# A change to a kernel

A Trainium2 kernel in raw Bass. Each change is traced through the code before it is run; then its result is given, and at the end why.

## The inputs

From the reference program:

~~~python
kernel_name = 'mk_xattn_ffn_d1_seqx_r4_2a9f97'
~~~

The reference program's inputs, by name, type and shape:

~~~text
x: float32 [4, 512, 512]
ctx_512: float32 [4, 512, 128]
L0_xattn_Wq: float32 [128, 128]
L0_xattn_Wk: float32 [128, 128]
L0_xattn_gamma_raw: float32 []
L0_ffn_router_w: float32 [8, 512]
L0_ffn_gate_w: float32 [8, 512, 352]
L0_ffn_up_w: float32 [8, 512, 352]
L0_ffn_down_w: float32 [8, 352, 512]
L0_ffn_s_gate_w: float32 [512, 704]
L0_ffn_s_gate_b: float32 [704]
L0_ffn_s_up_w: float32 [512, 704]
L0_ffn_s_up_b: float32 [704]
L0_ffn_s_down_w: float32 [704, 512]
L0_ffn_s_down_b: float32 [512]
~~~

## The kernel

This version passes the check below. Parts that the changes do not touch are left out, as marked.

~~~python
from contextlib import ExitStack
import concourse.bass as bass
from concourse import mybir
F32 = mybir.dt.float32
F16 = mybir.dt.float16
I32 = mybir.dt.int32
U32 = mybir.dt.uint32
ALU = mybir.AluOpType
ACT = mybir.ActivationFunctionType
AX = mybir.AxisListType
P = 128
NB, S, D = 4, 512, 512
TB = S // P
# ... lines 14 to 16 left out
KD = D // P
E, TOPK = 8, 2
I = 352
SI = 704
# ... lines 21 to 32 left out
XS, WS, HS = 16.0, 64.0, 4.0
XW = XS * WS
HW = HS * WS
DOWN_ROWS = [0, 128, I - P]
DOWN_ZERO = [0, 0, 2 * P - (I - P)]
SH_ROWS = [0, 128, 256, 384, 512, SI - P]
SH_TAIL = SI - 5 * P
SH_ZERO = [0, 0, 0, 0, 0, P - SH_TAIL]
DC, SC = len(DOWN_ROWS), len(SH_ROWS)
GU = 2 * I
GU_HI, GU_LO = 0, KD * GU
DN_HI, DN_LO = 2 * KD * GU, 2 * KD * GU + DC * D
EW = DN_LO + DC * D
SH = (E - 2) * EW
SG_HI, SG_LO = SH, SH + KD * 2 * SI
SD_HI, SD_LO = SH + 2 * KD * 2 * SI, SH + 2 * KD * 2 * SI + SC * D
# ... lines 49 to 59 left out
def weight_units():
    units = []
    for c in range(KD):
        g, u = 2 * c * SI, (2 * c + 1) * SI
        units.append(([("s_gate", None, c * P, 0, SI)], SG_HI + g, SG_LO + g, SI, 0))
        units.append(([("s_up", None, c * P, 5 * P, SH_TAIL), ("s_up", None, c * P, 0, 5 * P)], SG_HI + u, SG_LO + u, SI, 0))
    for q in range(SC):
        rows = [SH_ROWS[q]] if q < SC - 1 else [SI - SH_TAIL, SI - SH_TAIL]
        units.append(([("s_down", None, row, 0, D) for row in rows], SD_HI + q * D, SD_LO + q * D, D, SH_ZERO[q]))
    for r in range(E):
        b = r * EW
        for c in range(KD):
# ... lines 72 to 74 left out
    return units
UNITS = weight_units()
EARLY = 2 * KD
PER_EXPERT = KD + DC
RANKED = EARLY + SC
SECOND = RANKED + PER_EXPERT
LATE = RANKED + (E - 2) * PER_EXPERT
LAST = LATE + PER_EXPERT
def act_tiles(b):
    return MAX_ACT_TILES if b == 1 else 2
def counts_before(b):
    return PROBES * sum(act_tiles(i) for i in range(b))
SUMMED = 2
# ... lines 88 to 95 stand in the diff
BLOCK_UNITS = 2
AHEAD = sum(FIRST_AT) - PER_EXPERT
assert sum(FIRST_LOW) + 1 == PER_EXPERT
assert AHEAD + sum(SECOND_AT) + BLOCK_UNITS * HEAD_BLOCKS == len(UNITS) - SECOND
assert all(AHEAD + sum(SECOND_AT) + BLOCK_UNITS * min(4 * r - 1, HEAD_BLOCKS) >= PER_EXPERT * r for r in range(1, E))
def place_of(n):
    return (n - RANKED) % PLACES
def stage_counts():
    at, out = [0] * PLACES, []
    for n, (src, *_) in enumerate(UNITS):
        if n < RANKED:
            out.append(16 * len(src))
        else:
            at[place_of(n)] += 16 * len(src)
            out.append(at[place_of(n)])
    return out
STAGED = stage_counts()
def build(nc, x, ctx_in, wq, wk, gamma, router, gate, up, down, s_gate, s_gate_b, s_up, s_up_b, s_down, s_down_b,
# ... lines 114 to 117 left out
    def sem(name):
        return es.enter_context(nc.semaphore(name))
    def staged(n):
        cols = UNITS[n][3]
        if n < RANKED:
            at = 3 * EW + 2 * SI * n
            return W[:, at:at + 2 * cols].bitcast(F32), d_early[n]
        place = place_of(n)
        if place < 2:
            return stage[:, place, 0:cols], d_stage[place]
        return simf[:, (place - 2) * SI:(place - 2) * SI + cols], d_stage[place]
    dram = {"gate": gate, "up": up, "down": down, "s_gate": s_gate, "s_up": s_up, "s_down": s_down}
    W = sb("W", [P, E * EW], F16)
# ... lines 131 to 138 left out
    xT = sb("xT", [P, 2, KD, S], F16)
# ... lines 140 to 147 left out
    rwT = sb("rwT", [P, KD, 2 * E], F16)
# ... lines 149 to 179 left out
    zeros16 = ylast[:, 0, :].bitcast(F16)
    oneh = W[:, 3 * EW:3 * EW + 2 * NT * P].rearrange("p (a b) -> p a b", a=2 * NT)
    marks = W[:, 4 * EW:4 * EW + 4 * NT * BCOLS]
    valh, eqh = (marks[:, s * 2 * NT * BCOLS:(s + 1) * 2 * NT * BCOLS].rearrange("p (a b) -> p a b", a=2 * NT) for s in range(2))
    tail_hi, tail_lo = (W[:, at + (SC - 1) * D:at + SC * D] for at in (SD_HI, SD_LO))
    xrow = [rows_a, rows_b]
    xe = W[:, EW + TB * 2 * D:EW + TB * 4 * D].bitcast(F32).rearrange("p (t d) -> p t d", t=TB)
    xs = [xe, xb]
    ys = W[:, 2 * EW:2 * EW + TB * 2 * D].bitcast(F32).rearrange("p (t d) -> p t d", t=TB)
    sigB = W[:, 2 * EW + TB * 2 * D:2 * EW + TB * 2 * D + 4 * S].bitcast(F32).rearrange("p (t s) -> p t s", t=2)
# ... lines 190 to 194 left out
    xT2 = xT[:, :, :, :].rearrange("p s c t -> p (s c t)")[:, 0:4 * KD * P].rearrange("p (a s c t) -> p a s c t", a=2, s=2, c=KD)
# ... lines 196 to 248 left out
    bank = [es.enter_context(nc.psum_tensor(f"bank{i}", [P, 512], F32)) for i in range(8)]
    d_w = sem("d_w")
    d_in = sem("d_in")
    d_early = [sem(f"d_early{i}") for i in range(RANKED)]
# ... lines 253 to 275 left out
    s_xsum = sem("s_xsum")
    s_sigA = sem("s_sigA")
    s_A = sem("s_A")
    s_AT = sem("s_AT")
    s_x1 = sem("s_x1")
    s_var = sem("s_var")
    s_aff = sem("s_aff")
    s_xa = sem("s_xa")
    s_rstd = sem("s_rstd")
# ... lines 285 to 289 left out
    s_lg = sem("s_lg")
    s_lgc = sem("s_lgc")
    s_gu = sem("s_gu")
    s_sg = sem("s_sg")
    s_t2 = sem("s_t2")
    s_hhi = sem("s_hhi")
    s_hlo = sem("s_hlo")
    s_yps = sem("s_yps")
    s_y = sem("s_y")
    s_ehi = sem("s_ehi")
    s_key = sem("s_key")
    s_order = sem("s_order")
    s_whi = sem("s_whi")
# ... lines 303 to 308 stand in the diff
    s_nrm = sem("s_nrm")
    s_xhi = sem("s_xhi")
    s_x2hi = sem("s_x2hi")
    s_top2 = sem("s_top2")
    s_wt = sem("s_wt")
    s_sel = sem("s_sel")
    s_rank = sem("s_rank")
    s_oneh = sem("s_oneh")
    s_tabp = sem("s_tabp")
    s_route = sem("s_route")
    s_x2ps = sem("s_x2ps")
    s_x2 = sem("s_x2")
    s_gu2 = sem("s_gu2")
# ... lines 322 to 332 left out
    def normalised(b, t):
        if b == 0:
            return (s_xn, t + 1) if t < 2 else (s_xnD, t - 1)
# ... lines 336 to 339 left out
    def _(sp):
# ... lines 341 to 343 left out
        def load(n):
            place, loaded = staged(n)
            at = 0
            if n == RANKED - 1:
                for half, (name, _, row, col, cols) in enumerate(UNITS[n][0]):
                    sp.dma_start(place[half * SH_TAIL:(half + 1) * SH_TAIL, 0:cols], dram[name][row:row + SH_TAIL, :]).then_inc(loaded, 16)
                return
            for name, _, row, col, cols in UNITS[n][0]:
                sp.dma_start(place[:, at:at + cols], dram[name][row:row + P, col:col + cols]).then_inc(loaded, 16)
                at += cols
# ... lines 354 to 359 left out
        for n in range(EARLY):
# ... lines 361 to 365 left out
        for n, v in enumerate((s_gate_b, s_up_b)):
            for q in range(SC):
                if n == 0 and q == SC - 1:
                    sp.dma_start(bias[0:SH_TAIL, n, q:q + 1], v[5 * P:SI, :]).then_inc(d_in, 16)
                else:
                    sp.dma_start(bias[:, n, q:q + 1], v[SH_ROWS[q]:SH_ROWS[q] + P, :]).then_inc(d_in, 16)
        for n in range(EARLY, RANKED):
            load(n)
        def load_ranked(n, expert):
            last = n - PLACES
            if last >= RANKED:
                sp.wait_ge(s_wloD, lows_done(last + 1))
            place, loaded = staged(n)
            at = 0
            for name, _, row, _, cols in UNITS[n][0]:
                src = dram[name][bass.ds(expert, 1), row:row + P, :].rearrange("o p i -> p (o i)")
                sp.dma_start(place[:, at:at + cols], src).then_inc(loaded, 16)
                at += cols
# ... lines 384 to 405 left out
        for r in range(E):
            expert = sp.value_load(order[0:1, r:r + 1].bitcast(I32), min_val=0, max_val=E - 1)
            for n in range(RANKED + r * PER_EXPERT, RANKED + (r + 1) * PER_EXPERT):
# ... lines 409 to 414 left out
    def _(pool):
        chain = [0]
        def link(ins):
            chain[0] += 1
            ins.then_inc(s_pool, 1)
            pool.wait_ge(s_pool, chain[0])
        link(pool.memset(ident[:, :], 0.0))
        pool.affine_select(out=ident[:, :], in_=ident[:, :], compare_op=ALU.not_equal, fill=1.0, base=0,
                           pattern=[[-1, P]], channel_multiplier=1).then_inc(s_const, 1)
        pool.wait_ge(s_const, 1)
        pool.tensor_scalar(minus16[:, :], ident[:, :], -1.0 / WS, None, ALU.mult)
        pool.tensor_copy(ident16[:, :], ident[:, :]).then_inc(s_const, 1)
        pool.iota(rank8[:, :], [[1, 8]], base=1, channel_multiplier=0, allow_small_or_imprecise_dtypes=True).then_inc(s_const, 1)
        pool.memset(pw[:, 1, :], -0.5)
        for b in range(2):
            dve_tiles = TB - act_tiles(b)
            pool.memset(target[:, b, 0:dve_tiles], MIDDLE)
            last = pool.memset(target[:, b, dve_tiles:TB], 2 * MIDDLE - S)
        last.then_inc(s_const, 1)
        pool.wait_ge(s_const, 4)
        pool.memset(tail_lo[0:P - SH_TAIL, :], 0.0)
# ... lines 436 to 441 stand in the diff
        def add_shared(b, t, src):
            g = TB * b + t
            pool.wait_ge(s_y, g + 1)
            pool.wait_ge(d_x1, 16 * TB * (b + 1))
            pool.dma_start(out[g * P:(g + 1) * P, :], src, accum_op=ALU.add).then_inc(d_y[t], 16)
        def routing_constants():
            link(pool.memset(upper, 1.0))
            pool.memset(ones16, 1.0)
            pool.affine_select(out=upper, in_=upper, compare_op=ALU.is_gt, fill=0.0, base=0, pattern=[[1, P]],
                               channel_multiplier=-1).then_inc(s_const, 1)
            pool.wait_ge(s_A, NT)
            pool.iota(io8, [[1, E]], base=0, channel_multiplier=0, allow_small_or_imprecise_dtypes=True).then_inc(s_const, 1)
            pool.iota(k128, [[P, 16]], base=0, channel_multiplier=0, allow_small_or_imprecise_dtypes=True).then_inc(s_const, 1)
            pool.iota(iota, [[1, P]], base=0, channel_multiplier=0, allow_small_or_imprecise_dtypes=True).then_inc(s_const, 1)
            pool.iota(tokn.rearrange("p (g k) -> p g k", k=2), [[P, NT], [0, 2]], base=1, channel_multiplier=1, allow_small_or_imprecise_dtypes=True).then_inc(s_const, 1)
            pool.iota(dumf, [[0, 1]], base=DUMMY + 1, channel_multiplier=1, allow_small_or_imprecise_dtypes=True).then_inc(s_const, 1)
# ... lines 458 to 468 stand in the diff
                for t in range(TB):
                    add_shared(b - 1, t, ys[:, t, :])
        def gather(j, p):
            link2(pool.tensor_copy(gidx[:, p:p + 1], idx[:, bass.ds(j, 1)]), s_gi, j + 1)
            pool.indirect_dma_start(out=xrow[p][:, :], out_offset=None, in_=xn_dram,
                                    in_offset=bass.IndirectOffsetOnAxis(ap=gidx[:, p:p + 1], axis=0)).then_inc(d_xg[p], 16)
        def scatter(j, m, p):
            link2(pool.tensor_copy(sidx[:, p:p + 1], idx[:, bass.ds(j, 1)]), s_si, j + 1)
            if isinstance(j, int) and j == 0:
                for i in range(TB):
                    pool.wait_ge(d_y[i], 16 * NB)
            pool.wait_ge(s_y2, j + 1)
            if not (isinstance(j, int) and j == 0):
# ... lines 482 to 500 left out
        def step(j, m, p, fetch=True, alone=False, ends=False):
# ... lines 502 to 506 left out
            elif not alone:
                scatter(j - 1, m if p else m - 1, 1 - p)
        def close(j):
            scatter(j, j // 2, j % 2)
        def finish(j):
            for i in range(2):
                pool.wait_ge(d_sc[i], 16 * ((j + 2 - i) // 2))
                pool.wait_ge(d_xg[i], 16 * ((min(j + 3, BLOCKS - 1) + 2 - i) // 2))
        run_blocks(pool, used, step, close, finish)
    @block.scalar
    def _(act):
        loads = iter(range(EARLY, len(UNITS)))
        def split_hi(n):
            src, hi, lo, cols, zero = UNITS[n]
            if n == LATE:
                act.wait_ge(s_gu, NB * SC)
            if n == LAST:
# ... lines 524 to 530 stand in the diff
        act.wait_ge(s_wT, 1)
        act.activation(wqk[:, :], bank[0][:, 0:C], ACT.Copy).then_inc(s_wTc, 1)
        def early_hi(n):
            src, hi, lo, cols, zero = UNITS[n]
            place, loaded = staged(n)
            act.wait_ge(loaded, STAGED[n])
            act.activation(W[:, hi:hi + cols], place, ACT.Copy, scale=WS).then_inc(s_ehi, 1)
        def round_low(f):
            act.wait_ge(s_lowps, f + 1)
            lo = UNITS[PE_LOWS[f // 2]][2] + (f % 2) * (SI // 2)
            act.activation(W[:, lo:lo + SI // 2], bank[4 + f % 4][:, 0:SI // 2], ACT.Copy, scale=WS).then_inc(s_wloA, 1)
        def small_inputs():
            act.wait_ge(s_wT, 2)
            act.activation(rwT[:, :, 0:E], bank[2][:, 0:KD * E].rearrange("p (c e) -> p c e", c=KD), ACT.Copy, scale=WS).then_inc(s_wTc, 1)
            act.wait_ge(d_in, 16 * (3 + 2 * SC))
            act.wait_ge(s_const, 5)
            act.activation(tail_lo[0:1, :], ysh[0:1, 1, :], ACT.Copy, scale=HW).then_inc(s_wTc, 1)
            act.activation(gam[:, 1:2], gam[:, 0:1], ACT.Sigmoid).then_inc(s_gam, 1)
        def context_T(b):
            act.wait_ge(s_cT, 2 * b + 1)
            act.activation(qT[:, :], bank[0][:, :], ACT.Copy).then_inc(s_cTc, 1)
        def proj(b):
            act.wait_ge(s_cT, 2 * b + 2)
            act.activation(kT[:, :], bank[1][:, :], ACT.Copy).then_inc(s_cTc, 1)
        def scores(b, t):
            g = TB * b + t
            act.wait_ge(s_sim, g + 1)
            if b:
                act.wait_ge(s_AT, TB * b)
                act.wait_ge(s_x1, TB * (b - 1) + t + 1)
            act.activation(sim[:, t, :], bank[t % 2][:, :], ACT.Copy, scale=UNIT).then_inc(s_simc, 1)
        def sig_scores(b, t):
            g = TB * b + t
            act.wait_ge(s_simc, g + 1)
            if b:
                act.wait_ge(s_A, g - TB + 1)
            act.activation(sigs[t], sim[:, t, :], ACT.Sigmoid, scale=1.0 / ((C / HEADS) ** 0.5 * HEADS * UNIT)).then_inc(s_sigA, 1)
# ... lines 568 to 573 stand in the diff
            act.activation(sgt[dst, q % 2, :], bank[4 + 2 * (q % 2)][src, :], ACT.Silu, bias=bias[src, 0, q:q + 1],
                           scale=1.0 / XW).then_inc(s_sg, 1)
        def sh_hi(b, q):
            n = SC * b + q
            act.wait_ge(s_t2, n + 1)
            if b and q == 0:
                act.wait_ge(s_yps, TB * b)
            rows = slice(SH_ZERO[q], P)
            if q == SC - 1:
                act.activation(hS[rows, 1, q, :], sgt[rows, q % 2, :], ACT.Copy, scale=HS / XW)
            act.activation(hS[rows, 0, q, :], sgt[rows, q % 2, :], ACT.Copy, scale=HS / XW).then_inc(s_hhi, 1)
        def normalise(b, t):
            if t == 0:
                act.wait_ge(s_nrm, b + 1)
                act.wait_ge(d_x1, 16 * TB * (b + 1))
            act.activation(xs[b % 2][:, t, :], xs[b % 2][:, t, :], ACT.Identity, bias=aff[:, 1, t:t + 1],
                           scale=rstd[:, t:t + 1]).then_inc(s_xn, 1)
        def x_hi(b, t):
# ... lines 592 to 595 left out
            act.activation(xT[:, 0, :, t * P:(t + 1) * P], bank[2 + t % 2][:, :].rearrange("p (c t) -> p c t", c=KD),
                           ACT.Copy).then_inc(s_xhi, 1)
# ... lines 598 to 602 left out
        def apply_ln(b):
            act.wait_ge(s_aff, b + 1)
            for t in range(TB):
                act.activation(xs[b % 2][:, t, :], xs[b % 2][:, t, :], ACT.Identity, bias=aff[:, 1, t:t + 1],
                               scale=aff[:, 0, t:t + 1]).then_inc(s_xa, 1)
        def shared_out(b, t, dst):
# ... lines 609 to 612 left out
            act.activation(dst, bank[4 + t][:, :], ACT.Copy, scale=1.0 / HW).then_inc(s_y, 1)
        def x_total(b, t):
# ... lines 615 to 617 left out
            if b or t > 1:
                act.wait_ge(s_xsum, X_STEPS * b + max(t - 1, 0))
            act.activation(sgt[:, t % 2, :], xs[b][:, t, :], ACT.Copy, accum_out=x_sum[:, 0, t:t + 1]).then_inc(s_xsum, 1)
        def x_mean(b):
            act.wait_ge(s_xsum, X_STEPS * b + TB)
            act.activation(x_sum[:, 1, :], x_sum[:, 0, :], ACT.Copy, scale=-1.0 / D).then_inc(s_xsum, 1)
        def x_square(b, t):
            act.wait_ge(s_xsum, X_STEPS * b + TB + max(t, 1))
            act.activation(sgt[:, t % 2, :], xs[b][:, t, :], ACT.Square, bias=x_sum[:, 1, t:t + 1],
                           accum_out=x_sum[:, 2, t:t + 1]).then_inc(s_xsum, 1)
# ... lines 628 to 641 left out
        def first_batch():
# ... lines 643 to 648 left out
            x_mean(0)
            count(0, 3)
            for t in range(TB):
                x_square(0, t)
            small_inputs()
            for t in range(TB):
                sig_scores(0, t)
            context_T(1)
            split_some(SC)
            apply_ln(0)
            proj(1)
            for f in range(4):
                round_low(f)
# ... lines 662 to 669 stand in the diff
            sh_sig(0, 0)
            count(1, 1)
            count(1, 2)
            sh_hi(0, 0)
            sh_sig(0, 1)
            count(1, 3)
            context_T(2)
            sh_hi(0, 1)
            sh_sig(0, 2)
            for t in range(TB):
                sig_scores(1, t)
            proj(2)
            sh_hi(0, 2)
# ... lines 683 to 710 left out
        for b in range(NB):
            if b == 0:
                first_batch()
            elif b == 1:
                second_batch()
            else:
                later_batch(b)
            if b + 1 < NB:
                for t in range(TB):
                    scores(b + 1, t)
            for t in range(TB if b else 2):
                normalise(b, t)
            x_hi(b, 0)
            x_hi(b, 1)
            if b:
                shared_out(b - 1, 0, ys[:, 0, :])
                shared_out(b - 1, 1, ys[:, 1, :])
            if 0 < b < NB - 1:
                count(b + 1, 0)
# ... lines 730 to 735 stand in the diff
        act.wait_ge(s_xnT, NT)
        for q in range(SC):
            sh_sig(NB - 1, q)
            if q == 0:
                act.wait_ge(s_top2, 1)
                act.activation(wt[:, 0, :], wt[:, 1, :], ACT.Sigmoid, scale=1.0 / XW).then_inc(s_wt, 1)
                act.wait_ge(s_wt, 1)
                act.activation(wt[:, 1, :], wt[:, 1, :], ACT.Sigmoid, scale=-1.0 / XW).then_inc(s_wt, 1)
                act.wait_ge(s_wt, 2)
                for i in range(TB):
                    act.wait_ge(d_xn[i], 16 * NB)
                act.dma_start(xn_dram[0:T, D:ROW // 2].rearrange("(g p) c -> p g c", p=P),
                              wtn.rearrange("p (g c) -> p g c", c=2)).then_inc(d_wt, 16)
# ... lines 749 to 753 left out
        def routed_x(j, p):
# ... lines 755 to 757 left out
            act.activation(xT2[:, p, 0, :, :], bank[0][:, :].rearrange("p (c t) -> p c t", c=KD), ACT.Copy).then_inc(s_x2hi, 1)
# ... lines 759 to 764 left out
        def routed_sig(j, p):
            act.wait_ge(s_gu2, j + 1)
            act.activation(sg2[:, p, :], bank[4 + 2 * p][:, 0:I], ACT.Silu, scale=1.0 / XW).then_inc(s_sig2, 1)
        def routed_h(j, p):
# ... lines 769 to 771 left out
            act.activation(hT2[:, 0, :, p, :], bank[1][:, 0:DC * P].rearrange("p (c t) -> p c t", c=DC), ACT.Copy).then_inc(s_h2hi, 1)
        def routed_y(j, m, p):
# ... lines 774 to 778 left out
            act.activation(y2[:, p, :], bank[2 + p][:, :], ACT.Copy, scale=wcol[:, bass.ds(j, 1)]).then_inc(s_y2, 1)
        def step(j, m, p, fetch=True, alone=False, ends=False):
# ... lines 781 to 785 left out
            if isinstance(j, int) and 0 < j < HEAD_BLOCKS:
                split_some(BLOCK_UNITS)
            routed_sig(j, p)
            if first_block:
                split_some(BLOCK_UNITS)
                shared_out(NB - 1, TB - 1, ylasts[TB - 1])
            elif not alone:
                routed_y(j - 1, m if p else m - 1, 1 - p)
        act.wait_ge(s_route, 1)
        def close(j):
            routed_h(j, j % 2)
            routed_y(j, j // 2, j % 2)
        def finish(j):
            pass
# ... lines 800 to 808 stand in the diff
            pe.wait_ge(s_ehi, n + 1)
            pe.wait_ge(s_const, 2)
            if f >= 4:
                pe.wait_ge(s_wloA, f - 3)
            o = bank[4 + f % 4][:, 0:SI // 2]
            hi = UNITS[n][1] + at
            pe.matmul(o, ident[:, :], staged(n)[0][:, at:at + SI // 2], start=True, stop=False)
            pe.matmul(o, minus16[:, :], W[:, hi:hi + SI // 2], start=False, stop=True).then_inc(s_lowps, 1)
        pe.wait_ge(s_zero, 1)
        keep_on(4)
        pe.wait_ge(s_const, 1)
        pe.wait_ge(d_w, 32)
        pe.matmul(bank[0][:, 0:C], below[:, 0:C], below[:, C:2 * C], start=True, stop=True).then_inc(s_wT, 1)
        def transpose_router():
            pe.wait_ge(d_in, 16 * (3 + 2 * SC))
            for c in range(KD):
# ... lines 825 to 850 left out
        def transpose_A(b, t):
# ... lines 852 to 867 left out
            last.then_inc(s_AT, 1)
# ... lines 869 to 874 left out
        def transpose_xn(b, t):
# ... lines 876 to 879 left out
            for c in range(KD):
                last = pe.transpose(bank[2 + t % 2][:, c * P:(c + 1) * P], xs[b % 2][:, t, c * P:(c + 1) * P], ident[:, :])
            last.then_inc(s_xnT, 1)
        def logits(b):
            pe.wait_ge(s_xT, TB * (b + 1))
            pe.wait_ge(s_simc, min(TB * (b + 2), NT))
            for t in range(TB):
                o = bank[0][:, 2 * t * E:2 * (t + 1) * E]
                for c in range(KD):
                    xh, xl = (xT[:, s, c, t * P:(t + 1) * P] for s in range(2))
                    pe.matmul(o, xh, rwT[:, c, :], start=(c == 0), stop=False)
                    last = pe.matmul(o, xl, rwT[:, c, :], start=False, stop=(c == KD - 1))
            last.then_inc(s_lg, 1)
        def shared_up(b, q):
            n = SC * b + q
            if n == 0:
                pe.wait_ge(s_wloD, KD)
# ... lines 897 to 901 left out
            elif b:
                pe.wait_ge(s_y, TB * b - 2 + 2 * q)
            for w in range(2 if q < SC - 1 else 1):
                o = bank[4 + 2 * (q % 2) + w][:, :]
                for c in range(KD):
                    at = (2 * c + w) * SI + q * P + w * SH_TAIL
                    wh, wl = W[:, SG_HI + at:SG_HI + at + P], W[:, SG_LO + at:SG_LO + at + P]
                    pe.matmul(o, wh, xT[:, 0, c, :], start=(c == 0), stop=False)
                    pe.matmul(o, wh, xT[:, 1, c, :], start=False, stop=False)
                    last = pe.matmul(o, wl, xT[:, 0, c, :], start=False, stop=(c == KD - 1))
            last.then_inc(s_gu, 1)
        def down_part(b, t, tiles, last=False):
            o = bank[4 + t][:, :]
            for q in tiles:
                pe.wait_ge(s_hlo, SC * b + q + 1)
                hh, hl = (hS[:, s, q, t * P:(t + 1) * P] for s in range(2))
                wh, wl = W[:, SD_HI + q * D:SD_HI + (q + 1) * D], W[:, SD_LO + q * D:SD_LO + (q + 1) * D]
                pe.matmul(o, hh, wh, start=(q == 0), stop=False)
                if q < SC - 1:
                    pe.matmul(o, hh, wl, start=False, stop=False)
                    done = pe.matmul(o, hl, wh, start=False, stop=False)
                else:
                    done = pe.matmul(o, hl, wl, start=False, stop=True)
            if last:
                done.then_inc(s_yps, 1)
        def shared_down(b, t):
            down_part(b, t, range(SC), True)
# ... lines 929 to 940 stand in the diff
            for t in range(2):
                down_part(b, t, [SC - 1], True)
        def rank():
            pe.wait_ge(s_sel, 1)
            pe.wait_ge(s_const, N_CONST)
            pe.matmul(bank[2][:, 0:NT * E], upper, selsum, start=True, stop=False)
            for g in range(NT - 1):
                k = NT - 1 - g
                pe.matmul(bank[2][:, (g + 1) * E:NT * E].rearrange("p (g e) -> p g e", g=k), ones16,
                          selsum[:, g * E:(g + 1) * E].rearrange("p (g e) -> p g e", g=1).to_broadcast([P, k, E]),
                          start=False, stop=(g == NT - 2))
            for g in range(NT):
                last = pe.matmul(bank[3][:, 0:E], ones16, selsum[:, g * E:(g + 1) * E], start=(g == 0), stop=(g == NT - 1))
            last.then_inc(s_rank, 1)
# ... lines 955 to 962 left out
        keep_on(1)
        context_T(0)
        keep_on(2)
        proj(0)
        keep_on(2)
        for t in range(TB):
            scores(0, t)
        transpose_router()
        for f in range(4):
            form_low(f)
        for b in range(NB):
            if b:
                for q in range(SC - 1):
                    shared_up(b - 1, q)
                    if b + 1 < NB and q == 1:
                        context_T(b + 1)
                    if b + 1 < NB and q == 2:
                        proj(b + 1)
# ... lines 981 to 986 stand in the diff
                transpose_A(b, t)
            if b == 0:
                for f in range(4, LOW_PARTS):
                    form_low(f)
            if b:
                shared_up(b - 1, SC - 1)
                down_first(b - 1, (0, 1))
            if b + 1 < NB:
                for t in range(TB):
                    scores(b + 1, t)
            if b:
                down_first(b - 1, (2,))
            transpose_xn(b, 0)
# ... lines 1000 to 1016 left out
        def routed_x(j, m, p):
# ... lines 1018 to 1022 left out
            for c in range(KD):
                last = pe.transpose(bank[0][:, c * P:(c + 1) * P], xrow[p][:, c * P:(c + 1) * P], ident[:, :])
            last.then_inc(s_x2ps, 1)
        def routed_up(j, p, at, between=None):
# ... lines 1027 to 1032 left out
            for c in range(KD):
                if between and c == KD // 2:
                    between()
                hi, lo = at + (GU_HI + c * GU), at + (GU_LO + c * GU)
                xh, xl = xT2[:, p, 0, c, :], xT2[:, p, 1, c, :]
                f, z = c == 0, c == KD - 1
                pe.matmul(og, xh, W[:, bass.ds(hi, I)], start=f, stop=False)
                pe.matmul(ou, xh, W[:, bass.ds(hi + I, I)], start=f, stop=False)
                pe.matmul(og, xh, W[:, bass.ds(lo, I)], start=False, stop=False)
                pe.matmul(ou, xh, W[:, bass.ds(lo + I, I)], start=False, stop=False)
                pe.matmul(og, xl, W[:, bass.ds(hi, I)], start=False, stop=z)
                last = pe.matmul(ou, xl, W[:, bass.ds(hi + I, I)], start=False, stop=z)
# ... lines 1045 to 1052 left out
        def routed_down(j, p, at):
# ... lines 1054 to 1057 left out
            for c in range(DC):
                hh, hl = hT2[:, 0, c, p, :], hT2[:, 1, c, p, :]
                wh, wl = W[:, bass.ds(at + (DN_HI + c * D), D)], W[:, bass.ds(at + (DN_LO + c * D), D)]
# ... lines 1061 to 1066 left out
        def step(j, m, p, fetch=True, alone=False, ends=False):
# ... lines 1068 to 1073 left out
            if not isinstance(j, int):
                pe.wait_ge(s_wloD, lows_done(len(UNITS)))
            elif j == 0:
                pe.wait_ge(s_wloD, lows_done(SECOND))
            elif j % 4 == 0 and j < HEAD_BLOCKS:
                pe.wait_ge(s_wloD, lows_done(SECOND + j // 4 * PER_EXPERT))
# ... lines 1080 to 1085 left out
            elif not alone:
# ... lines 1087 to 1095 left out
    def _(dve):
        chain = [0]
        def link(ins):
            chain[0] += 1
            ins.then_inc(s_chain, 1)
            dve.wait_ge(s_chain, chain[0])
        dve.memset(ylast[:, :, :], 0.0).then_inc(s_zero, 1)
        def weight_lo(n):
            src, hi, lo, cols, zero = UNITS[n]
            if n < EARLY:
                dve.wait_ge(s_ehi, n + 1)
            else:
                dve.wait_ge(s_whi, n - EARLY + 1)
            rows = slice(P - SH_TAIL, P) if n == RANKED - 1 else slice(0, P)
            last = dve.scalar_tensor_tensor(W[rows, lo:lo + cols], staged(n)[0][rows], WS, W[rows, hi:hi + cols], ALU.mult, ALU.subtract)
            if zero and n >= RANKED:
                link(last)
                link(dve.memset(W[0:zero, hi:hi + cols], 0.0))
                last = dve.memset(W[0:zero, lo:lo + cols], 0.0)
            last.then_inc(s_wloD, 1)
        for n in range(KD - 1):
            weight_lo(n)
        dve.wait_ge(s_const, 4)
        def small_parts():
            dve.wait_ge(d_in, 16 * (3 + 2 * SC))
            dve.wait_ge(s_wTc, 3)
            dve.scalar_tensor_tensor(rwT[:, :, E:2 * E], bank[2][:, 0:KD * E].rearrange("p (c e) -> p c e", c=KD), WS,
                                     rwT[:, :, 0:E], ALU.mult, ALU.subtract)
            dve.scalar_tensor_tensor(tail_lo[32:33, :], ysh[0:1, 1, :], HW, tail_lo[0:1, :], ALU.mult, ALU.subtract).then_inc(s_rw, 1)
# ... lines 1125 to 1129 left out
        def row_stats(src, tiles):
            for t in tiles:
                last = dve.bn_stats(stats[:, t, :], src[:, t, :])
            return last
        def x_variance(b):
            dve.wait_ge(s_xsum, X_STEPS * (b + 1))
            dve.tensor_scalar(pw[:, 0, :], x_sum[:, 2, :], 1.0 / D, EPS, ALU.mult, ALU.add).then_inc(s_var, 1)
        def variance():
            for t in range(TB):
                last = dve.bn_aggr(mv[:, t, :], stats[:, t, :])
            link(last)
            dve.tensor_scalar(pw[:, 0, :], mv[:, :, 1], EPS, None, ALU.add).then_inc(s_var, 1)
        def score_stats(b, tiles):
            for t in tiles:
                dve.wait_ge(s_simc, TB * b + t + 1)
                last = dve.bn_stats(sim_stats[:, t, :], sim[:, t, :])
                if b == 0 and t == 0:
# ... lines 1147 to 1153 stand in the diff
            if b > 1:
                dve.wait_ge(d_x[b % 2], 16 * (b // 2 + 1))
                row_stats(xs[b % 2], range(0, 2))
            link(dve.tensor_scalar(spread[:, 0, :], sim_mv[:, :, 1], 1e-36, None, ALU.max))
            half = spread[:, 1, :].bitcast(I32)
            link(dve.tensor_scalar(half, spread[:, 0, :].bitcast(I32), 1, None, ALU.logical_shift_right))
            link(dve.tensor_scalar(half, half, HALF_BITS, None, ALU.add))
            std = spread[:, 1, :]
            dve.scalar_tensor_tensor(probe[:, 0, :], std, START_Z, sim_mv[:, :, 0], ALU.mult, ALU.add)
            dve.scalar_tensor_tensor(lo_[:, 0, :], std, START_Z - 1, sim_mv[:, :, 0], ALU.mult, ALU.add)
            dve.scalar_tensor_tensor(hi_[:, 0, :], std, START_Z + 1, sim_mv[:, :, 0], ALU.mult, ALU.add)
            for end, count in ((lo_, MIDDLE + SLOPE), (hi_, MIDDLE - SLOPE)):
                dve.memset(end[:, 1, 0:TB - act_tiles(b)], count)
                last = dve.memset(end[:, 1, TB - act_tiles(b):TB], 2 * count - S)
            link(last)
            dve.tensor_scalar(nprobe[:, :], probe[:, 0, :], -1.0, None, ALU.mult).then_inc(s_probe, 1)
        def threshold_probe(b, it):
            if b > 1 and it == 0:
                x_lo(b - 1, 0)
                x_lo(b - 1, 1)
            for t in range(TB - act_tiles(b)):
                last = dve.tensor_scalar(above[:, t, :], sim[:, t, :], probe[:, 0, t:t + 1], None, ALU.is_ge, ALU.add,
                                         accum_out=probe[:, 1, t:t + 1])
            link(last)
            if b == 1 and it == 0:
                x_variance(1)
                copy_logits(0)
            if b == 1 and it == 1:
# ... lines 1182 to 1188 stand in the diff
            if b > 1 and it == 0:
                link(row_stats(xs[b % 2], range(2, TB)))
                x_lo(b - 1, 2)
                x_lo(b - 1, 3)
                variance()
            if b > 1 and it == 1:
                copy_logits(b - 1)
                largest_logits(range(0 if b == 2 else TB * (b - 1), TB * b))
            if b > 1 and it == 2:
                layer_norm_x(b)
            if b > 1 and it == 3:
                shared_hidden(b - 1, 0)
            wanted = target[:, int(b == 1), :]
            dve.wait_ge(s_cnt, counts_before(b) + act_tiles(b) * (it + 1))
            dve.tensor_tensor(msk[:, 0, :], probe[:, 1, :], wanted, ALU.is_ge)
            link(dve.tensor_tensor(msk[:, 1, :], probe[:, 1, :], wanted, ALU.is_lt))
# ... lines 1205 to 1208 left out
            if it < PROBES - 1:
                dve.tensor_tensor(over[:, :], lo_[:, 1, :], wanted, ALU.subtract)
                link(dve.tensor_tensor(dif[:, :, :], lo_[:, :, :], hi_[:, :, :], ALU.subtract))
# ... lines 1212 to 1214 left out
                dve.tensor_tensor(nprobe[:, :], dif[:, 0, :], lo_[:, 0, :], ALU.subtract)
                dve.tensor_tensor(probe[:, 0, :], lo_[:, 0, :], dif[:, 0, :], ALU.subtract).then_inc(s_probe, 1)
                dve.wait_ge(s_probe, PROBES * b + it + 2)
        def threshold_end(b):
# ... lines 1219 to 1231 left out
                    shared_hidden(b - 1, 2)
                if b == 0 and t == 1:
                    x_variance(0)
            if b == 0:
                gamma_parts()
                layer_norm_x(0)
            link(dve.tensor_scalar(dif[:, 0, :], hi_[:, 1, :], -1.0, float(KTH), ALU.mult, ALU.add))
            dve.tensor_scalar(msk[:, 0, :], hi_[:, 1, :], float(KTH - WIN), None, ALU.is_lt)
            dve.tensor_tensor(msk[:, 2, :], top[:, :, 0], hi_[:, 0, :], ALU.is_equal)
            dve.tensor_scalar(msk[:, 3, :], sim_mv[:, :, 1], WIDE, None, ALU.is_gt)
            link(dve.tensor_scalar(msk[:, 1, :], hi_[:, 1, :], float(KTH - 1), None, ALU.is_gt))
            dve.tensor_reduce(bad[:, 0:1], msk[:, :, :].rearrange("p k t -> p (k t)"), AX.X, ALU.max).then_inc(s_bad, 1)
            for t in range(TB):
# ... lines 1245 to 1253 stand in the diff
            link(dve.max(top[:, t, :], below[:, :]))
        def threshold_check(b):
            dve.wait_ge(s_badr, b + 1)
            link(dve.tensor_copy(badi[:, :], bad[:, 1:2]))
# ... lines 1258 to 1264 stand in the diff
            per_tile = 1 + 2 * rounds + 2
            with dve.If(missed > 0):
                for t in range(TB):
                    at = (TB * b + t) * per_tile
                    dve.tensor_copy(below[:, :], sim[:, t, :]).then_inc(s_fall, 1)
                    dve.wait_ge(s_fall, at + 1)
                    with dve.Fori(0, rounds) as r:
                        dve.max(top[:, t, :], below[:, :]).then_inc(s_fall, 1)
                        dve.wait_ge(s_fall, 2 * r + (at + 2))
                        dve.sem_inc(s_held, 1)
                        dve.match_replace(below[:, :], top[:, t, :], below[:, :], -3e38).then_inc(s_fall, 1)
                        dve.wait_ge(s_fall, 2 * r + (at + 3))
                    dve.max(top[:, t, :], below[:, :]).then_inc(s_fall, 1)
# ... lines 1278 to 1296 left out
        def residual(b):
            dve.wait_ge(s_A, TB * (b + 1))
            dve.wait_ge(s_xa, TB * (b + 1))
            for t in range(0 if b else SUMMED, TB):
                last = dve.scalar_tensor_tensor(xs[b % 2][:, t, :], sim[:, t, :], gam[:, 3:4], xs[b % 2][:, t, :], ALU.mult, ALU.add)
            link(last)
            if b:
                shared_hidden(b - 1, 4)
            for t in range(TB):
                g = TB * b + t
                dve.wait_ge(s_AT, g + 1)
                dve.scalar_tensor_tensor(xs[b % 2][:, t, :], bank[AT_BANK[t]][:, :], gam[:, 3:4], xs[b % 2][:, t, :], ALU.mult,
                                         ALU.add).then_inc(s_x1, 1)
            dve.wait_ge(s_x1, TB * (b + 1))
        def normalise(b):
            link(row_stats(xs[b % 2], range(TB)))
# ... lines 1313 to 1320 stand in the diff
            link(dve.tensor_scalar(rstd[:, :], rstd[:, :], XS, None, ALU.mult))
            dve.scalar_tensor_tensor(aff[:, 1, :], mv[:, :, 0], -1.0, rstd[:, :], ALU.mult, ALU.mult).then_inc(s_nrm, 1)
            if b == 0:
                dve.wait_ge(s_nrm, 1)
                dve.wait_ge(d_x1, 16 * TB)
# ... lines 1326 to 1331 stand in the diff
        def x_lo(b, t):
            dve.wait_ge(s_xhi, TB * b + t + 1)
            cols = slice(t * P, (t + 1) * P)
            dve.tensor_tensor(xT[:, 1, :, cols], bank[2 + t % 2][:, :].rearrange("p (c t) -> p c t", c=KD), xT[:, 0, :, cols],
                              ALU.subtract).then_inc(s_xT, 1)
        def copy_logits(b):
            dve.wait_ge(s_lg, b + 1)
            tiles = slice(TB * b, TB * (b + 1))
            halves = bank[0][:, 0:2 * TB * E].rearrange("p (t s e) -> p t s e", t=TB, s=2)
            link(dve.tensor_copy(lg[:, tiles, :], halves[:, :, 0, :]))
            dve.tensor_tensor(lg[:, tiles, :], halves[:, :, 1, :], lg[:, tiles, :], ALU.add).then_inc(s_lgc, 1)
            dve.wait_ge(s_lgc, b + 1)
        def largest_logits(tiles):
# ... lines 1345 to 1350 left out
        def shared_lo(b, q):
            n = SC * b + q
            dve.wait_ge(s_hhi, n + 1)
            rows = slice(SH_ZERO[q], P)
            low = hS[:, 1, q, :] if q < SC - 1 else hS[0:SH_TAIL, 0, q, :]
            dve.scalar_tensor_tensor(low, sgt[rows, q % 2, :], HS / XW, hS[rows, 0, q, :], ALU.mult,
                                     ALU.subtract).then_inc(s_hlo, 1)
        def shared_hidden(b, q, last_lo=True):
# ... lines 1359 to 1362 left out
            rows = slice(SH_ZERO[q], P)
            ups = bank[5 + 2 * (q % 2)] if q < SC - 1 else bank[4 + 2 * (q % 2)]
            dve.scalar_tensor_tensor(sgt[rows, q % 2, :], ups[rows, :], biasS[rows, 1, q:q + 1], sgt[rows, q % 2, :],
# ... lines 1366 to 1383 left out
        dve.tensor_tensor(wt[:, 1, :], mx[:, :, 0], mx[:, :, 1], ALU.subtract).then_inc(s_top2, 1)
# ... lines 1385 to 1397 left out
        link(dve.scalar_tensor_tensor(key, nblk, float(E), io8, ALU.mult, ALU.subtract))
# ... lines 1399 to 1417 left out
        later = iter(range(RANKED, len(UNITS)))
        def later_weights(k):
            for _ in range(k):
                weight_lo(next(later))
        def one_hots(q):
            at = slice(GROUP * q, GROUP * (q + 1))
# ... lines 1424 to 1459 left out
        def routed_x(j, p):
# ... lines 1461 to 1467 left out
            dve.tensor_tensor(xT2[:, p, 1, :, :], bank[0][:, :].rearrange("p (c t) -> p c t", c=KD), xT2[:, p, 0, :, :],
                              ALU.subtract).then_inc(s_x2, 1)
# ... lines 1470 to 1475 left out
        def routed_h(j, p):
            dve.wait_ge(s_h2hi, j + 1)
            dve.tensor_tensor(hT2[:, 1, :, p, :], bank[1][:, 0:DC * P].rearrange("p (c t) -> p c t", c=DC),
                              hT2[:, 0, :, p, :], ALU.subtract).then_inc(s_h2lo, 1)
# ... lines 1480 to 1539 left out
~~~

## The check

Each version is built for the chip and then run in the instruction-level simulator with its race detector on. The run must end, and the outputs must be finite and agree with the reference within bounds. A version can fail by a data race, a semaphore race, a deadlock, NaN or inf, wrong values, a read of memory that it has not written, or a refusal by the build. The simulator fills memory that was never written with NaN and refuses most reads of bytes that still belong to an earlier tile. The race detector takes semaphore waits and drains, with what follows from them, as order. Queue order serves between TensorE's matmuls and transposes, except in the row-tile case below; on another engine it does not order a compute instruction's write after an earlier compute instruction's read, whatever the distance. It also counts as data races, when nothing orders them, two engines on one PSUM bank and 32-partition quadrant, reads included; two matmuls from different row tiles of one tiling mode into one bank and quadrant; and two Pool instructions in which different Q7 cores both read or both write the same 16 partitions, the cores being counted from each operand's start partition. A wait on an engine's compute instruction covers its earlier compute instructions. Most reads of SBUF or PSUM bytes last written under another tensor's name are refused, padding included.

## Change 1, to the kernel above

~~~diff
--- before.py
+++ after.py
@@ -88,8 +88,9 @@
 X_STEPS = 2 * TB + 1
 PE_LOWS = range(KD, 2 * KD)
 LOW_PARTS = 2 * len(PE_LOWS)
+POOL_LOWS = range(2 * KD, 2 * KD + SC - 1)
 def lows_done(n):
-    return n - len(PE_LOWS)
+    return n - len(PE_LOWS) - len(POOL_LOWS)
 FIRST_AT = [0, 2, 2, 2, 1, 1]
 FIRST_LOW = [0, 0, 2, 2, 0, 2]
 SECOND_AT = [2, 2, 2, 0]
@@ -303,6 +304,8 @@
     s_wloD = sem("s_wloD")
     s_lowps = sem("s_lowps")
     s_wloA = sem("s_wloA")
+    s_scaled = sem("s_scaled")
+    s_wloP = sem("s_wloP")
     s_cnt = sem("s_cnt")
     s_probe = sem("s_probe")
     s_xnD = sem("s_xnD")
@@ -436,6 +439,14 @@
         link(pool.memset(hS[0:P - SH_TAIL, 1, SC - 1, :], 0.0))
         link(pool.memset(hS[32:33, 1, SC - 1, :], 1.0))
         pool.memset(hS[0:1, 1, SC - 1, :], 1.0).then_inc(s_const, 1)
+        def scale_weight(n):
+            st, loaded = staged(n)
+            pool.wait_ge(loaded, STAGED[n])
+            pool.tensor_scalar(st, st, WS, 1.0, ALU.mult, ALU.mult).then_inc(s_scaled, 1)
+        def weight_lo(n):
+            src, hi, lo, cols, zero = UNITS[n]
+            pool.wait_ge(s_whi, n - EARLY + 1)
+            pool.tensor_tensor(W[:, lo:lo + cols], staged(n)[0], W[:, hi:hi + cols], ALU.subtract).then_inc(s_wloP, 1)
         def power(n):
             pool.wait_ge(s_var, n + 1)
             pool.tensor_tensor(rstd[:, :], pw[:, 0, :], pw[:, 1, :], ALU.pow).then_inc(s_rstd, 1)
@@ -458,11 +469,22 @@
             pool.wait_ge(s_badr, NB)
             pool.wait_ge(s_const, N_CONST - 3)
             pool.tensor_copy(iota16, iota).then_inc(s_const, 1)
+        for n in POOL_LOWS:
+            scale_weight(n)
         for b in range(NB):
             power(2 * b)
             pool.wait_ge(s_bad, b + 1)
             pool.partition_all_reduce(bad[:, 1:2], bad[:, 0:1], P, bass.bass_isa.ReduceOp.max).then_inc(s_badr, 1)
+            if b == 0:
+                pool.wait_ge(s_AT, 1)
+                pool.wait_ge(s_scaled, len(POOL_LOWS))
+                for n in POOL_LOWS[:4]:
+                    weight_lo(n)
             power(2 * b + 1)
+            if b == 0:
+                pool.wait_ge(s_xnD, 2)
+                for n in POOL_LOWS[4:]:
+                    weight_lo(n)
             if b == NB - 1:
                 routing_constants()
             if b:
@@ -524,7 +546,9 @@
                 act.wait_ge(s_yps, NT)
             place, loaded = staged(n)
             act.wait_ge(loaded, STAGED[n])
-            act.activation(W[:, hi:hi + cols], place, ACT.Copy, scale=WS).then_inc(s_whi, 1)
+            if n in POOL_LOWS:
+                act.wait_ge(s_scaled, n - EARLY + 1)
+            act.activation(W[:, hi:hi + cols], place, ACT.Copy, scale=1.0 if n in POOL_LOWS else WS).then_inc(s_whi, 1)
         def split_some(k):
             for _ in range(k):
                 split_hi(next(loads))
@@ -568,6 +592,8 @@
         def sh_sig(b, q):
             n = SC * b + q
             act.wait_ge(s_gu, n + 1)
+            if n == 0:
+                act.wait_ge(s_xsum, 2 * X_STEPS)
             if n >= 2:
                 act.wait_ge(s_hlo, n - 1)
             src, dst = (slice(0, P), slice(0, P)) if q < SC - 1 else (slice(0, SH_TAIL), slice(P - SH_TAIL, P))
@@ -662,8 +688,6 @@
             for t in range(TB):
                 x_total(1, t)
             x_mean(1)
-            for t in range(TB):
-                x_square(1, t)
             for f in range(4, LOW_PARTS):
                 round_low(f)
         def second_batch():
@@ -730,6 +754,8 @@
             x_hi(b, 2)
             x_hi(b, 3)
             if b == 0:
+                for t in range(TB):
+                    x_square(1, t)
                 count(1, 0)
         shared_out(NB - 2, 2, ys[:, 2, :])
         shared_out(NB - 2, 3, ys[:, 3, :])
@@ -800,9 +826,9 @@
         run_blocks(act, used, step, close, finish)
     @block.tensor
     def _(pe):
-        def keep_on(n):
+        def keep_on(n, o=bank[7]):
             for _ in range(n):
-                pe.matmul(bank[7][:, :], zeros16[:, 0:P], zeros16[:, 0:512], start=True, stop=True)
+                pe.matmul(o[:, :], zeros16[:, 0:P], zeros16[:, 0:512], start=True, stop=True)
         def form_low(f):
             n = PE_LOWS[f // 2]
             at = (f % 2) * (SI // 2)
@@ -929,12 +955,14 @@
         def down_first(b, tiles):
             pe.wait_ge(s_t2, SC * b + SC - 1 + (2 in tiles))
             if b == 0:
+                pe.wait_ge(s_wloP, len(POOL_LOWS))
                 pe.wait_ge(s_wloD, lows_done(RANKED))
             for t in tiles:
                 down_part(b, t, range(SC - 2))
         def shared_down_pair(b):
             pe.wait_ge(s_t2, SC * b + SC - 1)
             if b == 0:
+                pe.wait_ge(s_wloP, len(POOL_LOWS))
                 pe.wait_ge(s_wloD, lows_done(RANKED))
             for t in range(2):
                 down_part(b, t, range(SC - 1))
@@ -981,6 +1009,7 @@
             else:
                 context_T(1)
                 proj(1)
+                keep_on(7, bank[3])
                 for t in range(SUMMED):
                     masked_A(t)
             for t in range(TB):
@@ -1147,7 +1176,10 @@
                     weight_lo(3)
             return last
         def threshold_start(b):
-            link(score_stats(b, range(TB) if b == 0 else range(2, TB)))
+            if b == 0:
+                link(score_stats(0, range(TB)))
+            elif b > 1:
+                link(score_stats(b, range(2, TB)))
             for t in range(TB):
                 last = dve.bn_aggr(sim_mv[:, t, :], sim_stats[:, t, :])
             link(last)
@@ -1182,7 +1214,6 @@
                 shared_hidden(0, 0)
             if b == 1 and it == 2:
                 layer_norm_x(1)
-                weight_lo(12)
             if b == 1 and it == 3:
                 shared_hidden(0, 1)
                 weight_lo(13)
@@ -1245,9 +1276,6 @@
                 last = dve.scalar_tensor_tensor(pick[:, t, :], rank8[:, :], dif[:, 0, t:t + 1], top[:, t, :], ALU.is_equal, ALU.mult)
             link(last)
             link(dve.tensor_reduce(thr[:, :], pick[:, :, :], AX.X, ALU.add))
-            if b == 0:
-                weight_lo(8)
-                weight_lo(9)
         def threshold_below(t):
             link(dve.scalar_tensor_tensor(below[:, :], sim[:, t, :], hi_[:, 0, t:t + 1], sim[:, t, :], ALU.is_gt, ALU.subtract,
                                           reverse1=True))
@@ -1258,7 +1286,6 @@
             if b:
                 shared_hidden(b - 1, 3)
             else:
-                weight_lo(10)
                 small_parts()
             missed = dve.value_load(badi[0:1, 0:1], min_val=0, max_val=1)
             rounds = KTH // 8
@@ -1313,8 +1340,6 @@
             variance()
             if b:
                 shared_lo(b - 1, SC - 1)
-            else:
-                weight_lo(11)
             if b + 1 < NB:
                 score_stats(b + 1, range(0, 2))
             dve.wait_ge(s_rstd, 2 * b + 2)
@@ -1326,6 +1351,8 @@
                 for t in range(2, TB):
                     dve.tensor_scalar(xs[0][:, t, :], xs[0][:, t, :], rstd[:, t:t + 1], aff[:, 1, t:t + 1], ALU.mult,
                                       ALU.add).then_inc(s_xnD, 1)
+            if b == 0:
+                link(score_stats(1, range(2, TB)))
             if b in (0, NB - 1):
                 for t in range(TB):
                     x_lo(b, t)
~~~

### Trace

1. The hunks, in order.
 - `POOL_LOWS = range(8, 13)` is added, and `lows_done` falls by a further 5.
 - Semaphores `s_scaled` and `s_wloP` are added.
 - Pool gains `scale_weight` (in place on the early staging) and `weight_lo` (staging minus hi, into the low half in `W`).
 - Pool's main loop calls them before `b == 0`, after its all-reduce, and after `power(1)`.
 - `split_hi` waits on `s_scaled` and uses scale 1.0 for units 8 to 12.
 - `sh_sig` waits `s_xsum` 18 at n = 0.
 - The four `x_square(1, t)` move behind `x_hi(0, 3)`.
 - `keep_on` takes a bank, and seven matmuls go to `bank[3]`.
 - `down_first` and `shared_down_pair` wait `s_wloP` 5.
 - DVE's statistics for batch 1, tiles 2 and 3, move into `normalise(0)`.
 - DVE's `weight_lo(8)` to `weight_lo(12)` are removed.

2. Counts of `s_wloD`. EARLY = 8, SC = 6, RANKED = 14. DVE still does units 0, 1, 2, 3, 13, then 14 onward. `lows_done(14)` = 14 - 4 - 5 = 5, which is exactly those five. `lows_done(21)` = 12 = 5 + 7, and `lows_done(len(UNITS))` loses the same nine units. `shared_up` waits KD = 4, met by units 0 to 3. The counts agree.

3. Do the two halves still describe the same weight? Before, hi = fp16(64·w) and lo = 64·w - hi. Now Pool writes 64·w over the staging, Act copies it with scale 1.0, and Pool subtracts hi. Multiplying by 64 is exact here, so the pair is unchanged. Each of units 8 to 12 has one 512-column source and `SH_ZERO` 0, so no zero rows are lost. Unit 13, with its odd rows, stays on DVE and Act with WS. Operands are fp32 and fp16 in SBUF; no PSUM is touched, which the Trainium skill (GPSIMD Engine Reference) forbids to Pool. Values hold.

4. Who orders the in-place scale? Pool waits `loaded` at `STAGED[n]` = 16 before writing. Act waits `s_scaled` n - 7: unit 8 at 1, unit 10 at 3, unit 12 at 5, matching Pool's order of increments. Pool's own reread comes after `pool.wait_ge(s_scaled, len(POOL_LOWS))`; the later unit 12 follows that same wait. Pool reads hi after `s_whi` n - 7, where `loads` starts at unit 8, so unit 12 needs 5. All operands start at partition 0 and cover 128 rows, so each Q7 core keeps to its own 16 partitions.

5. Could later users of the staging overtake Pool's reads? Unit 8 starts at 3·EW + 11264 with EW = 8704, and unit 12 ends near 5·EW + 512, so `marks` at 4·EW overlaps if it runs past 4·EW + 2560. Those are routing buffers. PE waits `s_wloP` 5 in the first `down_first`, whose results lead to `s_yps`, later `s_y`, and the routing long afterwards. The destination SD_LO lies above 6·EW, away from the staging. PE reads it only behind `s_wloP` 5, and later batches follow on PE. Ordered.

6. Can Pool's new waits form a ring? Act reaches `split_some(SC)` needing `s_scaled` 1 to 5, which need only loads, and Pool scales before `power(0)`. Pool's all-reduce comes before the new `s_AT` wait, so `threshold_check(0)` gets `s_badr`. Then `s_AT` 1 comes from PE's first `transpose_A`, with nothing in it asking for `s_wloP`. Units 8 to 11 need `s_whi` 4, produced in Act's first batch before `apply_ln(0)`. `power(1)` follows and gives `s_rstd` 2. Only after it does Pool wait `s_xnD` 2, from DVE's two `tensor_scalar` instructions for tiles 2 and 3. Then unit 12 makes `s_wloP` 5. No ring.

7. The moved statistics: `link(score_stats(1, range(2, TB)))` waits `s_simc` 7 and 8. Act issues `scores(1, t)` before its own `normalise(0, t)`. Those wait `s_AT` 4 and `s_x1` up to 4, produced by `transpose_A` and `residual(0)`. PE's `scores(1)` precede `transpose_xn`. DVE's `s_xnD` increments precede the new statistics, so Pool is not held either. The new link covers the earlier statistics of tiles 0 and 1, since a wait on a compute instruction covers the earlier compute instructions of that engine. Hence `threshold_start(1)` may go to `bn_aggr` without its old link; the old readers of `sim_stats` were linked in `threshold_start(0)`.

8. The squares. X_STEPS = 9. After batch 0 the count is 9; totals and mean make 14. `x_square(1, 0)` and `(1, 1)` wait 14, `(1, 2)` waits 15, `(1, 3)` waits 16, and the last makes 18. They write `sgt`, which `sh_sig(0, 0)` next writes. Is that write ordered? The former link through `round_low` and PE has gone, but `act.wait_ge(s_xsum, 2 * X_STEPS)` supplies 18. `x_variance(1)` also waits 18. The squares precede `count(1, 0)` and need no probe. `xs[1]` is rewritten by `apply_ln(1)` only after `s_aff` 2, downstream of that variance.

9. `keep_on(7, bank[3])` comes with `form_low` holding banks 4 to 7, so the default bank 7 would clash with Act's `round_low`. Printed users at this point are bank 0 and 1 for context and scores, and bank 2 for the router. Bank 3 next serves `masked_A`'s matmul on PE, in queue order. `zeros16` was cleared before `s_zero`. Some of the projection and `masked_A` lines are left out, so an earlier reader of bank 3 cannot be fully excluded; no printed line shows one.

10. Waits lost with DVE's removed units were on `s_whi` 1 to 5. `small_parts` keeps `s_wTc` 3, which lies before `split_some` on Act but after `sig_scores`' inputs; `residual` keeps `s_xa` 4, later on Act than every one of those splits. `weight_lo(13)` still waits `s_whi` 6. No printed access depended on the removed ones alone.

11. The riskiest new access is the in-place scaling of the staging shared by Pool and Act, closed by `act.wait_ge(s_scaled, n - EARLY + 1)` and Pool's wait for 5. The relocated `sgt` writes are closed by the wait for 18. What remains is the unseen history of bank 3. The forecast is that the version passes.

Verdict before the run: it passes the check (chance of passing: 83 in 100).

### Result

The version passed the check.

## Why change 1 passed

A near version failed with a data race:

~~~text
RaceCondition: Serialization hazard (Pool instruction with Q7 core 0 reading SBUF partitions 64-79 then Pool instruction with Q7 core 4 reading SBUF partitions 64-79): the earlier instruction is Pool instruction #36 and engine Pool is only synchronized with Pool instructions through #35 when the current instruction issues; two Q7 cores both reading, or both writing, the same 16 SBUF partitions at the same time can corrupt data and hang the Pool engine (seen on trn2 hardware). Make the Pool engine wait for the earlier instruction's completion before it issues the current one.
Earlier instruction:
[cut]
~~~

From that version to this one (the hunks that bear on the fault; 9 others are left out):

~~~diff
--- before.py
+++ after.py
@@ -89,5 +89,5 @@
 PE_LOWS = range(KD, 2 * KD)
 LOW_PARTS = 2 * len(PE_LOWS)
-POOL_LOWS = range(2 * KD, 2 * KD + SC)
+POOL_LOWS = range(2 * KD, 2 * KD + SC - 1)
 def lows_done(n):
     return n - len(PE_LOWS) - len(POOL_LOWS)
@@ -447,9 +447,5 @@
             src, hi, lo, cols, zero = UNITS[n]
             pool.wait_ge(s_whi, n - EARLY + 1)
-            rows = slice(0, P)
-            if n == RANKED - 1:
-                pool.wait_ge(s_wloP, len(POOL_LOWS) - 1)
-                rows = slice(P - SH_TAIL, P)
-            pool.tensor_tensor(W[rows, lo:lo + cols], staged(n)[0][rows], W[rows, hi:hi + cols], ALU.subtract).then_inc(s_wloP, 1)
+            pool.tensor_tensor(W[:, lo:lo + cols], staged(n)[0], W[:, hi:hi + cols], ALU.subtract).then_inc(s_wloP, 1)
         def power(n):
             pool.wait_ge(s_var, n + 1)
@@ -1213,4 +1217,5 @@
             if b == 1 and it == 3:
                 shared_hidden(0, 1)
+                weight_lo(13)
             if b > 1 and it == 0:
                 link(row_stats(xs[b % 2], range(2, TB)))
~~~

The riskiest spot is Pool's subtraction beside other Pool work. The near version's `POOL_LOWS = range(2 * KD, 2 * KD + SC)` ran to unit 13, and `weight_lo` took `rows = slice(P - SH_TAIL, P)` there. SH_TAIL = 704 - 640 = 64, so the operands start at partition 64 and Q7 core 0 reads 64-79. A Pool instruction starting at partition 0 reads 64-79 with core 4. That is the message's pair.

`pool.wait_ge(s_wloP, len(POOL_LOWS) - 1)` ordered the earlier units before unit 13, but nothing made Pool wait after it. The later instruction is likely `power(2)`'s `tensor_tensor`; the message is cut before naming it.

Here `range(2 * KD, 2 * KD + SC - 1)` ends at unit 12, and `W[:, lo:lo + cols]` starts every operand at partition 0, so core k always has the same rows. Unit 13 is `weight_lo(13)` on DVE, where Q7 cores play no part.

The rule comes from the message and the check: cores are counted from the operand's start, and two of them reading the same 16 partitions need a wait. The Trainium skill (GPSIMD Engine Reference) adds that consecutive Pool instructions are no barrier between cores.

On a chip. No chip run of this version is shown, and a pass in the simulator leaves that open.

The trace in hindsight. Step 4 decided it: "All operands start at partition 0 and cover 128 rows", with step 3 noting that unit 13 stays on DVE. Step 11 instead ranked the in-place scaling highest.

Recounted and holding: `lows_done(RANKED)` = 5, `lows_done(SECOND)` = 12, EW = 8704, `s_simc` 7 and 8, `s_xsum` 14, 14, 15, 16, then 18. 

Step 5's "`marks` at 4·EW overlaps" rests on unprinted BCOLS: unit 8's staging starts 2560 columns past 4·EW. Step 6's claim about `transpose_A` and step 9's history of bank 3 rest on left-out lines; the pass settles both doubts for the simulator only.

To carry over. When work moves to Pool, compare the start partition of each operand with those of the Pool instructions before and after it: a different start can put another Q7 core on the same 16 partitions, and where both instructions read them, or both write them, a wait or an explicit drain is then needed on both sides.
